# A change to a kernel

A Trainium2 kernel in Tile for eight cores. Each change is traced through the code before it is run; then its result is given, and at the end why.

## The inputs

From the reference program:

~~~python
kernel_name = 'mk_flamingo_gated_d1_seqx_r4_ca9f71'
~~~

The reference program's inputs, by name, type and shape, before any split over the cores:

~~~text
x: bfloat16 [4, 512, 256]
ctx_512: bfloat16 [4, 1601, 128]
g_xattn: bfloat16 [1]
g_ffn: bfloat16 [1]
L0_xattn_Wk: bfloat16 [256, 256]
L0_xattn_bk: bfloat16 [256]
L0_xattn_Wq: bfloat16 [256, 256]
L0_xattn_bq: bfloat16 [256]
L0_xattn_Wv: bfloat16 [256, 256]
L0_xattn_bv: bfloat16 [256]
L0_xattn_Wck: bfloat16 [128, 256]
L0_xattn_bck: bfloat16 [256]
L0_xattn_Wcq: bfloat16 [256, 256]
L0_xattn_bcq: bfloat16 [256]
L0_xattn_Wcv: bfloat16 [128, 256]
L0_xattn_bcv: bfloat16 [256]
L0_xattn_Wp: bfloat16 [256, 256]
L0_xattn_bp: bfloat16 [256]
L0_ffn_sg: bfloat16 [704, 256]
L0_ffn_su: bfloat16 [704, 256]
L0_ffn_sd: bfloat16 [256, 704]
L0_ffn_rg: bfloat16 [7, 704, 256]
L0_ffn_ru: bfloat16 [7, 704, 256]
L0_ffn_rd: bfloat16 [7, 256, 704]
L0_ffn_wr: bfloat16 [7, 256]
L0_ffn_rb: bfloat16 [7]
~~~

## The kernel

This version passes the check below.

~~~python
from concourse import mybir
import concourse.bass as bass
from concourse.masks import make_identity
from concourse.kernels.custom_comms.mesh import tile_mesh_allgather_device
BF = mybir.dt.bfloat16
F32 = mybir.dt.float32
F16 = mybir.dt.float16
U32 = mybir.dt.uint32
I32 = mybir.dt.int32
AF = mybir.ActivationFunctionType
OP = mybir.AluOpType
PSUM = bass.MemoryType.PSUM
T = 512
C = 256
CC = 128
S = 1601
NCH = 13
SP = NCH * 128
NEG = -1.0e30
S_LOW, S_HIGH = 1.0e-25, 1.0e30
I = 704
E = 7
EPS = 1e-5
WIDE = 272
MOFF = [0, 128, 256, 384, 512, 576]
def input_shard_spec():
    b = ("core_a", "core_b")
    return {"x": (b, None, None), "ctx_512": (b, None, None)}
def kernel(tc, ins, outs):
    nc = tc.nc
    v, sc, gp, te, sy = nc.vector, nc.scalar, nc.gpsimd, nc.tensor, nc.sync
    x = ins["x"][0]
    ctx = ins["ctx_512"][0]
    W = {k[9:]: a[:] for k, a in ins.items() if k.startswith("L0_xattn_")}
    Fw = {k[7:]: a[:] for k, a in ins.items() if k.startswith("L0_ffn_")}
    out = outs[0][:]
    par_v = nc.vector.partition_id() % 2
    import contextlib
    with contextlib.ExitStack() as st:
        def pool(name, bufs, space=None):
            kw = {"space": space} if space else {}
            return st.enter_context(tc.tile_pool(name=name, bufs=bufs, **kw))
        cp = pool("const", 1)
        wp = pool("work", 2)
        pp = pool("probs", 4)
        hp = pool("hid", 4)
        psS = pool("psS", 2, PSUM)
        psV = pool("psV", 1, PSUM)
        psG = pool("psG", 2, PSUM)
        psD = pool("psD", 1, PSUM)
        def ct(shape, dt, name):
            return cp.tile(shape, dt, name=name)
        flow = []
        def run(gen):
            for _ in gen:
                pass
        made = {}
        def once(shape, dt, name):
            if name not in made:
                made[name] = ct(shape, dt, name)
            return made[name]
        xp = ct([128, 2, 2, C], BF, "xp")
        sy.dma_start(out=xp[:], in_=x.rearrange("(a p two) c -> p a two c", two=2, p=128))
        ctxT = ct([128, 1, SP], BF, "ctxT")
        sy.dma_start(out=ctxT[:, :, 0:1600], in_=ctx[0:1600, :], transpose=True)
        v.memset(ctxT[:, :, 1600:SP], 0.0)
        sy.dma_start(out=ctxT[:, 0, 1600:1601], in_=ctx[1600:1601, :].rearrange("a c -> c a"))
        xa = ct([128, 4, C], BF, "xa")
        sy.dma_start(out=xa[:], in_=x.rearrange("(a p) c -> p a c", p=128))
        def load_w(eng, name, k):
            t = ct([128, k, C], BF, "w_" + name)
            eng.dma_start(out=t[:], in_=W[name].rearrange("(k p) o -> p k o", p=128))
            return t
        bcol = ct([128, 4, 2], BF, "bcol")
        def load_b(eng, i, n):
            eng.dma_start(out=bcol[:, i, :], in_=W[n].rearrange("(k p) -> p k", p=128))
        Wck = load_w(sc, "Wck", 1)
        Wcq = load_w(sc, "Wcq", 2)
        load_b(sc, 0, "bcq")
        Wcv = load_w(sc, "Wcv", 1)
        Wk = load_w(sy, "Wk", 2)
        Wv = load_w(sy, "Wv", 2)
        Wq = load_w(sy, "Wq", 2)
        Wp = load_w(sy, "Wp", 2)
        identf = ct([128, 128], F32, "identf")
        ident = ct([128, 128], F16, "ident")
        half = ct([128, 4], F32, "halfc")
        hm = ct([128, 8, 1], F16, "hm")
        hmf = ct([128, 8], F32, "hmf")
        m2 = ct([128, 2, 64], BF, "m2")
        mask = ct([128, 1, 64], BF, "mask")
        Vc = ct([128, NCH, 16, 17], F16, "Vc")
        Vs = ct([128, 4, 16, 17], F16, "Vs")
        pz = ct([128, 8, 128], BF, "pz")
        bcolf = ct([128, 4, 2], F32, "bcolf")
        xo = ct([128, 2, C], BF, "xo")
        ho = ct([128, 2, C], F16, "ho")
        hoT = ct([128, 2, 256], F16, "hoT")
        KcT = ct([128, 2, SP], F16, "KcT")
        Qc = ct([128, 2, 2, 8, 128], F16, "Qc")
        Qs = ct([128, 2, 2, 8, 128], F16, "Qs")
        gT, uT, dT = [], [], []
        for e in range(E + 1):
            g_s = Fw["sg"] if e == 0 else Fw["rg"][e - 1]
            u_s = Fw["su"] if e == 0 else Fw["ru"][e - 1]
            d_s = Fw["sd"] if e == 0 else Fw["rd"][e - 1]
            g = ct([128, 2, I], BF, f"gT{e}")
            u = ct([128, 2, I], BF, f"uT{e}")
            d = ct([128, 6, C], BF, f"dT{e}")
            sy.dma_start(out=g[:], in_=g_s, transpose=True)
            sy.dma_start(out=u[:], in_=u_s, transpose=True)
            sy.dma_start(out=d[:, 0:5, :], in_=d_s[:, 0:640], transpose=True)
            sy.dma_start(out=d[:, 5:6, :], in_=d_s[:, 576:704], transpose=True)
            gT.append(g)
            uT.append(u)
            dT.append(d)
        def rstd_of(var, n):
            r = wp.tile([128, n], F32, name="rstd")
            ve = wp.tile([128, n], F32, name="ve")
            v.tensor_scalar(ve[:], var, EPS, None, OP.add)
            gp.tensor_tensor(r[:], ve[:], half[:, 0:n], OP.pow)
            return r
        def layernorm(dst, src, n):
            mv = wp.tile([128, n, 2], F32, name=f"mv{n}")
            for i in range(n):
                bs = wp.tile([128, 6], F32, name="bs")
                v.bn_stats(bs[:], src[:, i, :])
                v.bn_aggr(mv[:, i, :], bs[:])
            r = rstd_of(mv[:, :, 1], n)
            for i in range(n):
                v.tensor_scalar(dst[:, i, :], src[:, i, :], mv[:, i, 0:1], r[:, i:i + 1],
                                OP.subtract, OP.mult)
        def mask_heads(eng, Q, g, a, qb, h0, h1):
            n = h1 - h0
            return eng.tensor_tensor(Q[:, g, a, h0:h1], qb[:, a:a + 1, :].to_broadcast([128, n, 128]),
                              hm[:, h0:h1].to_broadcast([128, n, 128]), OP.mult)
        def queries(Q, Wx, bi, g, pool=psG, tag="gu"):
            ps = pool.tile([128, 512], F32, name="psq", tag=tag)
            for k in range(2):
                te.matmul(ps[:, 0:256], lhsT=Wx[:, k, 128 * g:128 * g + 128], rhs=hoT[:, k, :],
                          start=(k == 0), stop=(k == 1))
            qb = wp.tile([128, 2, 128], F16, name="qb")
            v.tensor_scalar(qb[:, 0], ps[:, 0:128], bcolf[:, bi, g:g + 1], None, OP.add)
            mask_heads(v, Q, g, 0, qb, 0, 4)
            done = mask_heads(v, Q, g, 0, qb, 4, 8).ins
            v.tensor_scalar(qb[:, 1], ps[:, 128:256], bcolf[:, bi, g:g + 1], None, OP.add)
            mask_heads(gp, Q, g, 1, qb, 0, 8)
            return done
        def value_pair(j, eng):
            ps = psG.tile([128, 512], F32, name="psv", tag="gu")
            n = min(2, NCH - j)
            for i in range(n):
                te.matmul(ps[:, 256 * i:256 * i + 256], lhsT=ctxT[:, 0, 128 * (j + i):128 * (j + i) + 128],
                          rhs=Wcv[:, 0, :], start=True, stop=True)
            r = 65 if j == 12 else 128
            src = ps[0:r, 0:256 * n].rearrange("p (j h d) -> p (j h) d", j=n, h=16)
            dst = Vc[0:r, j:j + n, :, 0:16].rearrange("p j h d -> p (j h) d")
            if eng is sc:
                sc.copy(dst, src)
            else:
                v.tensor_copy(dst, src)
        ET = mybir.EngineType
        with tc.manual_schedule(engines={ET.DVE, ET.PE, ET.Pool, ET.Activation}):
            make_identity(nc, identf[:])
            gp.memset(hmf[:], 1.0)
            gp.affine_select(out=hmf[:], in_=hmf[:], compare_op=OP.is_ge, fill=0.0, base=0,
                             pattern=[[-16, 8]], channel_multiplier=1)
            gp.affine_select(out=hmf[:], in_=hmf[:], compare_op=OP.is_ge, fill=0.0, base=15,
                             pattern=[[16, 8]], channel_multiplier=-1)
            v.memset(half[:], -0.5)
            v.memset(m2[:], 1.0)
            gp.affine_select(out=m2[:], in_=m2[:], compare_op=OP.is_ge, fill=0.0, base=0,
                             pattern=[[1, 2], [2, 64]], channel_multiplier=-1)
            v.memset(Vc[:, 0:12, :, 16:17], 1.0)
            v.memset(Vc[:, 12, :, :], 0.0)
            v.memset(Vc[0:65, 12, :, 16:17], 1.0)
            v.memset(Vs[:, :, :, 16:17], 1.0)
            v.tensor_copy(ident[:], identf[:])
            v.tensor_copy(hm[:, :, 0], hmf[:])
            for j in range(0, SP, 1024):
                ps = psS.tile([128, 1024], F32, name="psk0", tag="s")
                n = min(1024, SP - j)
                for i in range(0, n, 512):
                    w = min(512, n - i)
                    te.matmul(ps[:, i:i + w], lhsT=Wck[:, 0, 0:128], rhs=ctxT[:, 0, j + i:j + i + w],
                              start=True, stop=True)
                sc.copy(KcT[:, 0, j:j + n], ps[:, 0:n])
            value_pair(0, sc)
            value_pair(2, sc)
            v.tensor_copy(xo[:].unsqueeze(2), xp[:, :, bass.ds(par_v, 1), :])
            layernorm(ho, xo, 2)
            pts = [psD.tile([128, 1024], F16, name="pt0", tag="d"), psV.tile([128, 1024], F16, name="pt1", tag="pv")]
            for i in range(2):
                for k in range(2):
                    te.transpose(pts[k][:, 128 * i:128 * i + 128], ho[:, i, 128 * k:128 * k + 128], ident[:])
            for k in range(2):
                v.tensor_copy(hoT[:, k, :], pts[k][:, 0:256])
            v.tensor_copy(bcolf[:, 0:1], bcol[:, 0:1])
            begun = queries(Qc, Wcq, 0, 0, psD, "d")
            value_pair(4, sc)
            v.memset(pz[:], 0.0)
        rest = tc.issue_after(begun)
        rest.__enter__()
        v.tensor_copy(mask[:], m2[:, bass.ds(par_v, 1), :])
        mk = ct([128, 2, 128], BF, "mk")
        v.memset(mk[:, 0, 64:128], 0.0)
        v.memset(mk[:, 1, 0:64], NEG)
        v.tensor_scalar(mk[:, 0, 0:64], mask[:, 0, :], 1.0, -NEG, OP.subtract, OP.mult)
        v.tensor_copy(mk[:, 1, 64:128], mk[:, 0, 0:64])
        identb = ct([128, 128], BF, "identb")
        v.tensor_copy(identb[:], identf[:])
        ones = ct([128, 128], BF, "ones")
        v.memset(ones[:], 1.0)
        iota8 = ct([128, 8], F32, "iota8")
        gp.iota(iota8[:], pattern=[[1, 8]], base=0, channel_multiplier=0,
                allow_small_or_imprecise_dtypes=True)
        def cross_keys():
            for j in range(0, SP, 512):
                n = min(512, SP - j)
                ps = psG.tile([128, 512], F32, name="psk", tag="gu")
                te.matmul(ps[:, 0:n], lhsT=Wck[:, 0, 128:256], rhs=ctxT[:, 0, j:j + n], start=True, stop=True)
                v.tensor_copy(KcT[:, 1, j:j + n], ps[:, 0:n])
                yield
        load_b(gp, 1, "bq")
        load_b(gp, 2, "bv")
        load_b(gp, 3, "bcv")
        brow = ct([128, C], BF, "brow")
        gp.dma_start(out=brow[:], in_=W["bp"].partition_broadcast(128))
        gts = ct([128, 2], BF, "gts")
        gp.dma_start(out=gts[:, 0:1], in_=ins["g_xattn"][:].partition_broadcast(128))
        gp.dma_start(out=gts[:, 1:2], in_=ins["g_ffn"][:].partition_broadcast(128))
        rbb = ct([128, E], BF, "rbb")
        gp.dma_start(out=rbb[:], in_=Fw["rb"].partition_broadcast(128))
        wr = ct([128, C], BF, "wr")
        gp.memset(wr[:], 0.0)
        gp.dma_start(out=wr[0:E, :], in_=Fw["wr"])
        KsT = ct([128, 2, 512], F16, "KsT")
        haT = ct([128, 2, 512], F16, "haT")
        tg = ct([128, 2], F32, "tg")
        tgq = ct([128, 1], F32, "tgq")
        tgh = ct([128, 1], F32, "tgh")
        xb = ct([128, 2, C], F32, "xb")
        wrT = ct([128, 2, 8], F32, "wrT")
        def self_keys(g):
            ps = psG.tile([128, 512], F32, name="psks", tag="gu")
            for k in range(2):
                te.matmul(ps[:], lhsT=Wk[:, k, 128 * g:128 * g + 128], rhs=haT[:, k, :],
                          start=(k == 0), stop=(k == 1))
            v.tensor_copy(KsT[:, g, :], ps[:])
        def setup():
            value_pair(6, v)
            yield
            ha = ct([128, 4, C], F16, "ha")
            layernorm(ha, xa, 4)
            value_pair(8, v)
            yield
            for k in range(2):
                pt = psG.tile([128, 1024], F16, name="pt", tag="gu")
                for i in range(4):
                    te.transpose(pt[:, 128 * i:128 * i + 128], ha[:, i, 128 * k:128 * k + 128], ident[:])
                v.tensor_copy(haT[:, k, :], pt[:, 0:512])
                yield
            v.tensor_copy(bcolf[:, 1:4], bcol[:, 1:4])
            queries(Qs, Wq, 1, 0)
            yield
            value_pair(10, v)
            yield
            self_keys(0)
            value_pair(12, v)
            yield
            for j in range(4):
                ps = psG.tile([128, 512], F32, name="psvs", tag="gu")
                for k in range(2):
                    te.matmul(ps[:, 0:256], lhsT=haT[:, k, 128 * j:128 * j + 128], rhs=Wv[:, k, :],
                              start=(k == 0), stop=(k == 1))
                v.tensor_copy(Vs[:, j, :, 0:16], ps[:, 0:256].rearrange("p (h d) -> p h d", h=16))
                yield
            queries(Qc, Wcq, 0, 1)
            yield
            for _ in cross_keys():
                yield
            queries(Qs, Wq, 1, 1)
            self_keys(1)
            yield
            sc.activation(tg[:], gts[:], AF.Tanh)
            v.tensor_scalar(tgq[:], tg[:, 1:2], 0.25, None, OP.mult)
            v.tensor_scalar(tgh[:], tg[:, 1:2], 0.5, None, OP.mult)
            bvs = ct([128, 2, 1], F16, "bvs")
            v.tensor_tensor(bvs[:], bcolf[:, 2, :].unsqueeze(2), bcolf[:, 3, :].unsqueeze(2), OP.add)
            bvr = ct([128, 2, 128], F16, "bvr")
            v.tensor_copy(bvr[:], bvs[:].to_broadcast([128, 2, 128]))
            psb = psD.tile([128, 512], F32, name="psb", tag="d")
            for k in range(2):
                te.matmul(psb[:, 0:256], lhsT=bvr[:, k, :], rhs=Wp[:, k, :], start=(k == 0), stop=(k == 1))
            bpf = ct([128, C], F32, "bpf")
            v.tensor_tensor(bpf[:], psb[:, 0:256], brow[:], OP.add)
            for a in range(2):
                v.scalar_tensor_tensor(xb[:, a, :], bpf[:], tg[:, 0:1], xo[:, a, :], OP.mult, OP.add)
            yield
            wrf = ct([128, C], F32, "wrf")
            v.tensor_copy(wrf[:], wr[:])
            pt = psD.tile([128, 512], F32, name="ptw", tag="d")
            for k in range(2):
                te.transpose(pt[:, 128 * k:128 * k + 128], wrf[:, 128 * k:128 * k + 128], identf[:])
            v.tensor_copy(wrT[:], pt[:, 0:256].rearrange("p (k t) -> p k t", k=2)[:, :, 0:8])
        def attention(between, finish):
            todo = []
            for a in range(2):
                for g in range(2):
                    blocks = [(0, j) for j in range(NCH)]
                    blocks[11:11] = [(1, j) for j in range(2 * a + 2)]
                    todo += [(a, g, s, j, i == 0, i == len(blocks) - 1) for i, (s, j) in enumerate(blocks)]
            fifo = []
            pvs = {}
            oks = {}
            yTs = {0: [], 1: []}
            for n in range(len(todo) + 2):
                if n < len(todo):
                    a, g, s, j, _, _ = todo[n]
                    K, Q = (KcT, Qc) if s == 0 else (KsT, Qs)
                    part = s == 1 and j == 2 * a + 1
                    diag = s == 1 and j >= 2 * a
                    ps = psS.tile([128, 1024], F32, name="pss", tag="s")
                    if part:
                        te.matmul(ps[:, 0:512], lhsT=K[:, g, 128 * j:128 * j + 128],
                                  rhs=Q[:, g, a, :, 64:128], start=True, stop=True)
                        P = pz
                        sc.activation(P[:, :, 64:128], ps[:, 0:512].rearrange("p (h q) -> p h q", h=8),
                                      AF.Exp, scale=0.25)
                        v.tensor_tensor(P[:, :, 64:128], P[:, :, 64:128], mask[:].to_broadcast([128, 8, 64]), OP.mult)
                    else:
                        for i in range(2):
                            te.matmul(ps[:, 512 * i:512 * i + 512], lhsT=K[:, g, 128 * j:128 * j + 128],
                                      rhs=Q[:, g, a, 4 * i:4 * i + 4, :], start=True, stop=True)
                        P = pp.tile([128, 8, 128], BF, name="P")
                        sc.activation(P[:], ps[:].rearrange("p (h q) -> p h q", h=8), AF.Exp, scale=0.25)
                        if diag:
                            v.tensor_tensor(P[:, :, 0:64], P[:, :, 0:64], mask[:].to_broadcast([128, 8, 64]), OP.mult)
                    fifo.append(P)
                if n >= 2:
                    a, g, s, j, first, last = todo[n - 2]
                    V = Vc if s == 0 else Vs
                    P = fifo.pop(0)
                    if first:
                        pvs[g] = psV.tile([128, 512], F32, name="pv", tag="pv")
                    pvv = pvs[g][:, 0:272].rearrange("p (s h d) -> p s h d", s=2, h=8)
                    for h in range(8):
                        te.matmul(pvv[:, s, h, :], lhsT=P[:, h, :], rhs=V[:, j, 8 * g + h, :],
                                  start=(first and h == 0), stop=(last and h == 7), skip_group_check=True)
                    if last:
                        sums = wp.tile([128, 2, 8, 1], F32, name="sums")
                        v.tensor_copy(sums[:], pvv[:, :, :, 16:17])
                        rc = wp.tile([128, 2, 8, 1], F32, name="rc")
                        v.reciprocal(rc[:], sums[:])
                        tr = normalise(a, g, pvv, rc, yTs[a])
                        next(tr)
                        if g == 0:
                            oks[a] = wp.tile([128, 2], F32, name="ok")
                        sm = wp.tile([128, 2, 8, 1], F32, name="sm")
                        v.tensor_scalar(sm[:], sums[:], S_LOW, None, OP.is_gt)
                        v.scalar_tensor_tensor(sm[:], sums[:], S_HIGH, sm[:], OP.is_lt, OP.mult)
                        v.tensor_reduce(oks[a][:, g:g + 1], sm[:].rearrange("p s h o -> p (s h o)"),
                                        mybir.AxisListType.X, OP.min)
                        flow.append(tr)
                        if g == 1:
                            flow.append(finish(a, yTs[a], oks[a]))
                if n < len(todo) + 1:
                    between(n)
        def flag_of(a, ok):
            okb = wp.tile([128, 2], BF, name="okb")
            v.tensor_copy(okb[:], ok[:])
            ps = psG.tile([128, 512], F32, name="psok", tag="gu")
            te.matmul(ps[:, 0:2], lhsT=ones[:], rhs=okb[:], start=True, stop=True)
            bad = ct([128, 2], I32, f"bad{a}")
            v.tensor_scalar(bad[:], ps[:, 0:2], 127.5, None, OP.is_lt)
            v.tensor_tensor(bad[:, 0:1], bad[:, 0:1], bad[:, 1:2], OP.max)
            return bad
        def normalise(a, g, pvv, rc, yT, pool=psD, tag="d"):
                yt = wp.tile([128, 2, 8, 16], F32, name="yt")
                v.tensor_tensor(yt[:], pvv[:, :, :, 0:16], rc[:].to_broadcast([128, 2, 8, 16]), OP.mult)
                y = wp.tile([128, 8, 16], F16, name="y")
                v.tensor_tensor(y[:], yt[:, 0], yt[:, 1], OP.add)
                yield
                pt = pool.tile([128, 1024], F16, name="pty", tag=tag)
                te.transpose(pt[:, 0:128], y[:].rearrange("p h d -> p (h d)"), ident[:])
                if len(yT) == g:
                    yT.append(ct([128, 128], F16, f"yT{a}{g}"))
                v.tensor_copy(yT[g][:], pt[:, 0:128])
        def safe_attention(a, yT):
            nself = 128 * (2 * a + 2)
            mb_ = wp.tile([128, 2, 512], F32, name="mb")
            gp.memset(mb_[:], 0.0)
            gp.affine_select(out=mb_[:], in_=mb_[:], compare_op=OP.is_ge, fill=NEG, base=256 * a,
                             pattern=[[1, 2], [-1, 512]], channel_multiplier=2)
            mq = wp.tile([128, 1, 512], F32, name="mq")
            v.tensor_copy(mq[:], mb_[:, bass.ds(par_v, 1), :])
            for g in range(2):
                mx = wp.tile([128, 2, 8, 4], F32, name="mx")
                v.memset(mx[:], 3.0 * NEG)
                for h in range(8):
                    for c, j in enumerate(range(0, 1600, 512)):
                        n = min(512, S - j)
                        ps = psG.tile([128, 512], F32, name="psm", tag="gu")
                        te.matmul(ps[:, 0:n], lhsT=Qc[:, g, a, h, :], rhs=KcT[:, g, j:j + n], start=True, stop=True)
                        v.tensor_reduce(mx[:, 0, h, c:c + 1], ps[:, 0:n], mybir.AxisListType.X, OP.max)
                    ps = psG.tile([128, 512], F32, name="psm", tag="gu")
                    te.matmul(ps[:, 0:nself], lhsT=Qs[:, g, a, h, :], rhs=KsT[:, g, 0:nself], start=True, stop=True)
                    ms = wp.tile([128, 512], F32, name="ms")
                    v.tensor_tensor(ms[:, 0:nself], ps[:, 0:nself], mq[:, 0, 0:nself], OP.add)
                    v.tensor_reduce(mx[:, 1, h, 0:1], ms[:, 0:nself], mybir.AxisListType.X, OP.max)
                m = wp.tile([128, 2, 8], F32, name="m")
                v.tensor_reduce(m[:], mx[:], mybir.AxisListType.X, OP.max)
                md = wp.tile([128, 2, 8, 128], BF, name="md")
                for s in range(2):
                    for h in range(8):
                        v.tensor_scalar(md[:, s, h, :], ident[:], m[:, s, h:h + 1], -1.0, OP.mult, OP.mult)
                pv = psD.tile([128, 512], F32, name="pvs", tag="d")
                pvv = pv[:, 0:272].rearrange("p (s h d) -> p s h d", s=2, h=8)
                blocks = [(0, j) for j in range(NCH)] + [(1, j) for j in range(2 * a + 2)]
                for bi, (s, j) in enumerate(blocks):
                    K, V, Q = (KcT, Vc, Qc) if s == 0 else (KsT, Vs, Qs)
                    diag = s == 1 and j >= 2 * a
                    ps = psS.tile([128, 1024], F32, name="pss", tag="s")
                    for i in range(2):
                        o = ps[:, 512 * i:512 * i + 512]
                        te.matmul(o, lhsT=K[:, g, 128 * j:128 * j + 128], rhs=Q[:, g, a, 4 * i:4 * i + 4, :],
                                  start=True, stop=False)
                        te.matmul(o, lhsT=ones[:], rhs=md[:, s, 4 * i:4 * i + 4, :], start=False, stop=not diag)
                        if diag:
                            d = j - 2 * a
                            te.matmul(o, lhsT=identb[:], rhs=mk[:, d:d + 1, :].to_broadcast([128, 4, 128]),
                                      start=False, stop=True)
                    P = pp.tile([128, 8, 128], BF, name="P")
                    sc.activation(P[:], ps[:].rearrange("p (h q) -> p h q", h=8), AF.Exp, scale=0.25)
                    for h in range(8):
                        te.matmul(pvv[:, s, h, :], lhsT=P[:, h, :], rhs=V[:, j, 8 * g + h, :],
                                  start=(bi == 0 and h == 0), stop=(bi == len(blocks) - 1 and h == 7),
                                  skip_group_check=True)
                rc = wp.tile([128, 2, 8, 1], F32, name="rc")
                v.reciprocal(rc[:], pvv[:, :, :, 16:17])
                run(normalise(a, g, pvv, rc, yT, psG, "gu"))
        res = [ct([128, WIDE], BF, "res0"), ct([128, C], BF, "res1")]
        def post(a, yT, st):
            ps = psD.tile([128, 512], F32, name="psp", tag="d")
            for k in range(2):
                te.matmul(ps[:, 0:256], lhsT=yT[k][:], rhs=Wp[:, k, :], start=(k == 0), stop=(k == 1))
            acc = once([128, 1, C], F32, f"acc{a}")
            v.scalar_tensor_tensor(acc[:, 0, :], ps[:, 0:256], tg[:, 0:1], xb[:, a, :], OP.mult, OP.add)
            mv = wp.tile([128, 2], F32, name="mv")
            bs = wp.tile([128, 6], F32, name="bs")
            v.bn_stats(bs[:], acc[:, 0, :])
            v.bn_aggr(mv[:], bs[:])
            r = rstd_of(mv[:, 1:2], 1)
            h2 = wp.tile([128, C], F16, name="h2")
            v.tensor_scalar(h2[:], acc[:, 0, :], mv[:, 0:1], r[:], OP.subtract, OP.mult)
            yield
            yield
            yield
            pt = psD.tile([128, 1024], F16, name="pth", tag="d")
            for k in range(2):
                te.transpose(pt[:, 128 * k:128 * k + 128], h2[:, 128 * k:128 * k + 128], ident[:])
            h2T = once([128, 2, 128], F16, f"h2T{a}")
            v.tensor_copy(h2T[:], pt[:, 0:256].rearrange("p (k t) -> p k t", k=2))
            st.update(acc=acc, h2T=h2T, mv=mv, r=r)
            yield
        def route(a, st, gate):
            acc, mv, r = st["acc"], st["mv"], st["r"]
            h2 = wp.tile([128, C], F32, name="h2f")
            v.tensor_scalar(h2[:], acc[:, 0, :], mv[:, 0:1], r[:], OP.subtract, OP.mult)
            yield
            pt = psD.tile([128, 512], F32, name="ptf", tag="d")
            for k in range(2):
                te.transpose(pt[:, 128 * k:128 * k + 128], h2[:, 128 * k:128 * k + 128], identf[:])
            h2Tf = wp.tile([128, 2, 128], F32, name="h2Tf")
            v.tensor_copy(h2Tf[:], pt[:, 0:256].rearrange("p (k t) -> p k t", k=2))
            yield
            ps = psD.tile([128, 512], F32, name="psl", tag="d")
            for k in range(2):
                te.matmul(ps[:, 0:8], lhsT=h2Tf[:, k, :], rhs=wrT[:, k, :], start=(k == 0), stop=(k == 1))
            lg = wp.tile([128, 8], F32, name="lg")
            v.memset(lg[:, 7:8], -3.0e38)
            v.tensor_tensor(lg[:, 0:E], ps[:, 0:E], rbb[:], OP.add)
            top = wp.tile([128, 8], F32, name="top")
            v.max(top[:], lg[:])
            ix = wp.tile([128, 8], U32, name="ix")
            v.max_index(ix[:], top[:], lg[:])
            ixf = wp.tile([128, 2], F32, name="ixf")
            v.tensor_copy(ixf[:], ix[:, 0:2])
            dl = wp.tile([128, 1], F32, name="dl")
            v.tensor_tensor(dl[:], top[:, 0:1], top[:, 1:2], OP.subtract)
            th = wp.tile([128, 1], F32, name="th")
            sc.activation(th[:], dl[:], AF.Tanh, scale=0.5)
            w2 = wp.tile([128, 2], F32, name="w2")
            v.tensor_scalar(w2[:, 0:1], th[:], 1.0, gate[:], OP.add, OP.mult)
            v.tensor_scalar(w2[:, 1:2], th[:], -1.0, gate[:], OP.mult, OP.mult)
            v.tensor_tensor(w2[:, 1:2], w2[:, 1:2], gate[:], OP.add)
            o1 = wp.tile([128, 8], F32, name="o1")
            v.tensor_scalar(o1[:], iota8[:], ixf[:, 0:1], w2[:, 0:1], OP.is_equal, OP.mult)
            o2 = wp.tile([128, 8], F32, name="o2")
            v.tensor_scalar(o2[:], iota8[:], ixf[:, 1:2], w2[:, 1:2], OP.is_equal, OP.mult)
            we = once([128, 8], F32, f"we{a}")
            st.update(we=we, routed=v.tensor_tensor(we[:], o1[:], o2[:], OP.add).ins)
            yield
        def ffn_early(a, acc, h2T, we, routed):
            for e in range(E + 1):
                with tc.issue_after(routed):
                    v.memset(dT[e][0:64, 5, :], 0.0)
                hb = hp.tile([128, 6, 128], BF, name="hb")
                for m in range(0, 6, 2):
                    gu = psG.tile([128, 2, 2, 128], F32, name="gu", tag="gu")
                    for q, wt in enumerate((gT[e], uT[e])):
                        for r in range(2):
                            o = MOFF[m + r]
                            for k in range(2):
                                te.matmul(gu[:, q, r, :], lhsT=wt[:, k, o:o + 128], rhs=h2T[:, k, :],
                                          start=(k == 0), stop=(k == 1))
                    t = hp.tile([128, 2, 128], BF, name="t")
                    sc.activation(t[:], gu[:, 0], AF.Tanh, scale=0.5)
                    p = hp.tile([128, 2, 128], BF, name="p")
                    v.scalar_tensor_tensor(p[:], t[:], 1.0, gu[:, 0], OP.add, OP.mult)
                    v.tensor_tensor(hb[:, m:m + 2, :], p[:], gu[:, 1], OP.mult)
                    yield
                dn = psD.tile([128, 512], F32, name="dn", tag="d")
                for m in range(6):
                    te.matmul(dn[:, 0:256], lhsT=hb[:, m, :], rhs=dT[e][:, m, :], start=(m == 0), stop=(m == 5))
                w = tgh[:] if e == 0 else we[:, e - 1:e]
                dst = res[a][:, 0:C] if e == E else acc[:, 0, :]
                v.scalar_tensor_tensor(dst, dn[:, 0:256], w, acc[:, 0, :], OP.mult, OP.add)
                yield
        def ffn_late(a, acc, h2T, we):
            def down(e, hb):
                dn = (psD if e % 2 else psV).tile([128, 512], F32, name="dnb", tag="d" if e % 2 else "pv")
                for m in range(6):
                    te.matmul(dn[:, 0:256], lhsT=hb[:, m, :], rhs=dT[e][:, m, :], start=(m == 0), stop=(m == 5))
                    if m == 2:
                        yield
                w = tg[:, 1:2] if e == 0 else we[:, e - 1:e]
                dst = res[a][:, 0:C] if e == E else acc[:, 0, :]
                v.scalar_tensor_tensor(dst, dn[:, 0:256], w, acc[:, 0, :], OP.mult, OP.add)
                yield
            prev = iter(())
            for e in range(E + 1):
                hb = hp.tile([128, 6, 128], BF, name="hb")
                for m in range(0, 6, 3):
                    gu = psS.tile([128, 2, 4, 128], F32, name="gub", tag="s")
                    for q, wt in enumerate((gT[e], uT[e])):
                        for r in range(3):
                            o = MOFF[m + r]
                            for k in range(2):
                                te.matmul(gu[:, q, r, :], lhsT=wt[:, k, o:o + 128], rhs=h2T[:, k, :],
                                          start=(k == 0), stop=(k == 1))
                    t = hp.tile([128, 3, 128], BF, name="tb")
                    sc.activation(t[:], gu[:, 0, 0:3], AF.Silu)
                    v.tensor_tensor(hb[:, m:m + 3, :], t[:], gu[:, 1, 0:3], OP.mult)
                    next(prev, None)
                prev = down(e, hb)
            for _ in prev:
                pass
        ov = out.rearrange("b (a p two) c -> a p b (two c)", two=2, p=128)
        def share(a, name):
            every = ct([128, 8, WIDE if a == 0 else C], BF, f"every{a}{name}")
            tile_mesh_allgather_device(tc, every[:], res[a][:], "R p f -> S p R f",
                                       replica_groups=[list(range(8))])
            if a == 0:
                o4 = out.rearrange("b (a p two) c -> a p b two c", two=2, p=128)[0]
                for b in range(4):
                    (sy if b % 2 else sc).dma_start(out=o4[:, b], in_=every[:, 2 * b:2 * b + 2, 0:C])
            else:
                ev = every[:].rearrange("p (b two) c -> p b (two c)", two=2)
                sy.dma_start(out=ov[a, :, 0:2], in_=ev[:, 0:2])
                sc.dma_start(out=ov[a, :, 2:4], in_=ev[:, 2:4])
            return every
        pieces = setup()
        for _ in range(4):
            next(pieces)
        rest.__exit__(None, None, None)
        state = {}
        def finish(a, yT, ok):
            st = state[a] = {"y": yT}
            if a == 0:
                run(pieces)
            for _ in post(a, yT, st):
                yield
                if a == 1:
                    next(state["early"], None)
            if a == 1:
                run(state["early"])
            st["bad"] = flag_of(a, ok)
            yield
            yield from route(a, st, tgh if a else tgq)
            if a == 0:
                v.tensor_copy(res[0][:, C:WIDE], st["bad"][:, 0:1].to_broadcast([128, WIDE - C]))
                state["early"] = ffn_early(0, st["acc"], st["h2T"], st["we"], st["routed"])
        def between(n):
            if flow:
                if next(flow[0], None) is None and not flow[0].gi_frame:
                    flow.pop(0)
            if 0 not in state:
                next(pieces, None)
                if n < 8:
                    next(pieces, None)
            elif "early" in state and n % 8:
                next(state["early"], None)
        attention(between, finish)
        for gen in flow:
            run(gen)
        badA, yA = state[0]["bad"], state[0]["y"]
        badB, yB = state[1]["bad"], state[1]["y"]
        acc, h2T, we, routed = (state[1][k] for k in ("acc", "h2T", "we", "routed"))
        bad = ct([128, 2], I32, "bad")
        v.tensor_tensor(bad[:, 0:1], badA[:, 0:1], badB[:, 0:1], OP.max)
        with tc.issue_after(routed):
            again = share(0, "first")
        anyA = ct([128, 1], F32, "anyA")
        v.tensor_reduce(anyA[:], again[:, :, C:C + 1].rearrange("p r o -> p (r o)"), mybir.AxisListType.X, OP.max)
        v.tensor_copy(bad[:, 1:2], anyA[:])
        flags = [nc.values_load(bad[0:1, i:i + 1], min_val=0, max_val=1,
                                skip_runtime_bounds_check_because="a comparison's 0 or 1") for i in range(2)]
        with tc.manual_schedule(engines={mybir.EngineType.PE}):
            ffn_late(1, acc, h2T, we)
        with tc.If(flags[0] > 0):
            for a, y in ((0, yA), (1, yB)):
                safe_attention(a, y)
                st = {}
                run(post(a, y, st))
                run(route(a, st, tgh))
                ffn_late(a, st["acc"], st["h2T"], st["we"])
        with tc.If(flags[1] > 0):
            share(0, "again")
        share(1, "first")
~~~

## The check

Each version is built for the chip and then run in the instruction-level simulator with its race detector on. The run must end, and the outputs must be finite and agree with the reference within bounds. A version can fail by a data race, a semaphore race, a deadlock, NaN or inf, wrong values, a read of memory that it has not written, or a refusal by the build. The simulator fills memory that was never written with NaN and refuses most reads of bytes that still belong to an earlier tile. Tile gives a tile its slot at its first write; tiles of one tag take their slots in the order in which the code first writes them, while other ready work may be reordered; a deadlock over slots is found when the kernel is built.

## Change 1, to the kernel above

~~~diff
--- before.py
+++ after.py
@@ -106,11 +106,16 @@
             d_s = Fw["sd"] if e == 0 else Fw["rd"][e - 1]
             g = ct([128, 2, I], BF, f"gT{e}")
             u = ct([128, 2, I], BF, f"uT{e}")
-            d = ct([128, 6, C], BF, f"dT{e}")
+            d = ct([128, 5, C], BF, f"dT{e}")
             sy.dma_start(out=g[:], in_=g_s, transpose=True)
             sy.dma_start(out=u[:], in_=u_s, transpose=True)
             sy.dma_start(out=d[:, 0:5, :], in_=d_s[:, 0:640], transpose=True)
-            sy.dma_start(out=d[:, 5:6, :], in_=d_s[:, 576:704], transpose=True)
+            if e == 0:
+                dT5 = ct([128, E + 1, C], BF, "dT5")
+                sy.dma_start(out=dT5[:, 0:1, :], in_=d_s[:, 576:704], transpose=True)
+            if e == 1:
+                sy.dma_start(out=dT5[:, 1:E + 1, :].rearrange("p e c -> p (e c)").unsqueeze(1),
+                             in_=Fw["rd"].rearrange("e c i -> (e c) i")[:, 576:704], transpose=True)
             gT.append(g)
             uT.append(u)
             dT.append(d)
@@ -142,7 +147,7 @@
             qb = wp.tile([128, 2, 128], F16, name="qb")
             v.tensor_scalar(qb[:, 0], ps[:, 0:128], bcolf[:, bi, g:g + 1], None, OP.add)
             mask_heads(v, Q, g, 0, qb, 0, 4)
-            done = mask_heads(v, Q, g, 0, qb, 4, 8).ins
+            done = mask_heads(v if Q is Qc and g == 0 else gp, Q, g, 0, qb, 4, 8).ins
             v.tensor_scalar(qb[:, 1], ps[:, 128:256], bcolf[:, bi, g:g + 1], None, OP.add)
             mask_heads(gp, Q, g, 1, qb, 0, 8)
             return done
@@ -502,9 +507,9 @@
             st.update(we=we, routed=v.tensor_tensor(we[:], o1[:], o2[:], OP.add).ins)
             yield
         def ffn_early(a, acc, h2T, we, routed):
+            with tc.issue_after(routed):
+                v.memset(dT5[0:64], 0.0)
             for e in range(E + 1):
-                with tc.issue_after(routed):
-                    v.memset(dT[e][0:64, 5, :], 0.0)
                 hb = hp.tile([128, 6, 128], BF, name="hb")
                 for m in range(0, 6, 2):
                     gu = psG.tile([128, 2, 2, 128], F32, name="gu", tag="gu")
@@ -522,7 +527,7 @@
                     yield
                 dn = psD.tile([128, 512], F32, name="dn", tag="d")
                 for m in range(6):
-                    te.matmul(dn[:, 0:256], lhsT=hb[:, m, :], rhs=dT[e][:, m, :], start=(m == 0), stop=(m == 5))
+                    te.matmul(dn[:, 0:256], lhsT=hb[:, m, :], rhs=dT[e][:, m, :] if m < 5 else dT5[:, e, :], start=(m == 0), stop=(m == 5))
                 w = tgh[:] if e == 0 else we[:, e - 1:e]
                 dst = res[a][:, 0:C] if e == E else acc[:, 0, :]
                 v.scalar_tensor_tensor(dst, dn[:, 0:256], w, acc[:, 0, :], OP.mult, OP.add)
@@ -531,7 +536,7 @@
             def down(e, hb):
                 dn = (psD if e % 2 else psV).tile([128, 512], F32, name="dnb", tag="d" if e % 2 else "pv")
                 for m in range(6):
-                    te.matmul(dn[:, 0:256], lhsT=hb[:, m, :], rhs=dT[e][:, m, :], start=(m == 0), stop=(m == 5))
+                    te.matmul(dn[:, 0:256], lhsT=hb[:, m, :], rhs=dT[e][:, m, :] if m < 5 else dT5[:, e, :], start=(m == 0), stop=(m == 5))
                     if m == 2:
                         yield
                 w = tg[:, 1:2] if e == 0 else we[:, e - 1:e]
~~~

### Trace

1. The hunks, in order.
 - Weight loading: `d` shrinks from `[128, 6, C]` to `[128, 5, C]`. A new const tile `dT5`, `[128, E + 1, C]` = [128, 8, 256] BF, takes the sixth chunk of every expert through two transposing DMAs on `sy`, at e = 0 and e = 1.
 - `queries`: the second half mask (heads 4 to 8) goes to `gp` except for `Qc` with g = 0.
 - `ffn_early`: one `v.memset(dT5[0:64], 0.0)` replaces eight per-expert memsets.
 - `ffn_early` and `down`: for m = 5 the moving operand is `dT5[:, e, :]`, otherwise `dT[e][:, m, :]`.

2. Does the merged transpose put the right bytes in place? `Fw["rd"]` is indexed `[e - 1]` to a [256, 704] matrix, so it is [7, 256, 704]. `rearrange("e c i -> (e c) i")` merges two dims with strides 256·704 and 704 into 1792 rows of stride 704. The slice `[:, 576:704]` gives [1792, 128]. The destination `dT5[:, 1:E + 1, :]` flattens to 7·256 = 1792 contiguous elements per partition, and `unsqueeze(1)` makes it [128, 1, 1792].
 Row r = 256(e−1)+c lands at chunk e, column c, partition p = i − 576. For e = 1, r runs 0 to 255; for e = 4, 768 to 1023; for e = 7, 1536 to 1791. That matches `dT5[:, e, :]`. Chunk 0 comes from `sd` at e = 0. The form equals that of `ctxT[:, :, 0:1600]` with 1600 rows, and 1792 is also a multiple of 16. The dtype has 2 bytes, the destination is SBUF, and the issuer is `sy` (HWDGE), as the Trainium skill's DMA page requires for a transpose. Chunk 1 starts 512 bytes into the row, a multiple of 32. The indexing closes.

3. Does `d[:, 0:5, :]` still fit? `d_s[:, 0:640]` yields five chunks of 128, and the tile now has exactly five. Readers use m < 5 only. In bounds.

4. Is the zeroing equivalent? `MOFF[5]` = 576 and chunk 4 covers 512 to 639, so chunk 5 repeats 576 to 639 in partitions 0 to 63. `v.memset(dT5[0:64], 0.0)` clears those partitions for all eight experts, traced before the first matmul of `ffn_early`. `ffn_late` is traced later and inherits the zeros. The `with tc.issue_after(routed)` block closes before any yield, and `routed` is a DVE instruction, as the memset is. Tile orders the memset after both DMAs and before the reading matmuls, since all go through one tile. No race here.

5. Is the mask on GpSimd legal, and does `begun` keep its engine? The operands `qb`, `hm` and `Q` are all SBUF F16, so the PSUM ban on GpSimd is not touched. The call `queries(Qc, Wcq, 0, 0, psD, "d")` satisfies `Q is Qc and g == 0`, so `done` stays on DVE and `issue_after(begun)` still holds DVE work. The other three calls discard the return value. The two GpSimd mask instructions write disjoint head or `a` ranges of Q and each core works on its own 16 partitions. Closes.

6. The new name: is `"dT5"` free? `dT5 = ct([128, E + 1, C], BF, "dT5")` runs at e = 0. The same loop runs `d = ct([128, 5, C], BF, f"dT{e}")` for e = 0..7, since `range(E + 1)` is `range(8)`. The names are dT0, dT1, dT2, dT3, dT4, **dT5**, dT6, dT7. At e = 5 the string is `"dT5"`, identical to the new tile's name.

7. Does a shared name mean a shared slot? `ct` is `return cp.tile(shape, dt, name=name)` with no tag, and `cp = pool("const", 1)` has one buffer per tag. Tiles with the same tag share the `bufs` slots, and without a tag the name is the default.
 Could the default instead be something common to the call site in `ct`? Then `xp`, `ctxT`, `xa` and all later const tiles would share one slot. `ctxT` and `Wck` feed the same matmul, so the passing kernel could not exist. Could every call instead get a fresh tag despite the name? Then `wp.tile(..., name="rstd")` and `pp.tile([128, 8, 128], BF, name="P")` would not rotate: P is made in most of the score blocks, 2 KiB per partition each. The count in `attention` alone: two a × two g × 13 cross blocks plus 2·2 + 2·4 = 12 self blocks is 64 blocks, less the 4 `part` ones, so 60 tiles, and four slots each would be 480 KiB, above the 224 KiB partition. The name is therefore the tag. The helper `once` with its `made` dictionary also exists to avoid calling `ct` twice with one name.

8. What do two tiles of tag dT5 in one slot do? The slot is sized to the larger, 8·256·2 = 4096 bytes per partition. The first writer in code order is `sy.dma_start(out=dT5[:, 0:1, :], ...)` at e = 0, so the bulk tile takes the slot. The next is `sy.dma_start(out=d[:, 0:5, :], in_=d_s[:, 0:640], transpose=True)` at e = 5, the first write of the second tile. It needs the slot, so it waits for the release of the bulk tile, and a release depends on all accessors of that tile.

9. Who accesses the bulk tile? The two DMAs, the memset in `ffn_early`, and the m = 5 matmul of each e = 0..7 in `ffn_early`, in `ffn_late(1, ...)`, and in the `tc.If(flags[0] > 0)` block. Python variables stay distinct: `dT[5]` is the e = 5 tile and `dT5` is the bulk one, so no reader reaches the wrong object by name.

10. Does the release ever come? In `ffn_early`, expert 5's down product reads `dT[5][:, 0, :]` to `dT[5][:, 4, :]`, which needs the e = 5 DMA. That DMA needs the release. The release needs, among others, the same accumulation group's last matmul `dT5[:, 5, :]` at m = 5, which follows m = 0..4 in one `dn` group, and also experts 6 and 7, whose results chain through `acc`. So the DMA waits on matmuls that wait on the DMA: a cycle, and no reordering breaks it, since the release includes `ffn_late` too.
 In addition, the later `sy` transposes for e = 6 and 7 stand behind that DMA in the code, though the cycle does not need them.

11. Could it surface as a space refusal or stale read first? Space barely moves: eight tiles drop 512 bytes each, and the new one adds 4096, or less with the sharing. A stale read would require the slot to change hands while the bulk tile is live, which the release dependence prevents.

12. Weighing: the transpose layout, the zeroing and the GpSimd masks all hold. The name `"dT5"` collides with `f"dT{e}"` at e = 5 in a one-buffer pool, and the second tile can never obtain its slot. This is certain on every schedule and is met while the kernel is being built, so the forecast is a slot deadlock.

Verdict before the run: it deadlocks (chance of passing: 4 in 100).

### Result

The version deadlocked.

~~~text
concourse.bass_interp.DeadlockException: Deadlock detected!
Tile dT5_196 (needed by I-199, InstDmaTransposeAnt from kernel.py::112) is waiting for a slot of tag 'dT5' (without tag= or offset=, a tile's tag is its name) of pool 'const' (bufs=1); all of that tag's slots are held by dT5_167.
If the tiles on a line above must be live at the same time, raise bufs= for their tag or give some of them another tag.
Core 0, ins I-1729, InstMatmult from kernel.py::530 deadlocked waiting for instruction I-199, InstDmaTransposeAnt from kernel.py::112 to complete in instruction I-1729
Core 0, ins I-1730, InstMatmult from kernel.py::530 deadlocked waiting for instruction I-199, InstDmaTransposeAnt from kernel.py::112 to complete in instruction I-1730
Core 0, ins I-1730, InstMatmult from kernel.py::530 deadlocked waiting for instruction I-1729, InstMatmult from kernel.py::530 to start in instruction I-1730
Core 0, ins I-1731, InstMatmult from kernel.py::530 deadlocked waiting for instruction I-1730, InstMatmult from kernel.py::530 to start in instruction I-1731
Core 0, ins I-1734, InstMatmult from kernel.py::530 deadlocked waiting for ins
~~~

## Trying a fix

Steps 6 to 10 of the trace found this fault. The message's tag 'dT5' in pool 'const' (bufs=1) is the shared name: dT5_167 is the bulk tile, dT5_196 the expert tile at e = 5, I-199 its transposing DMA, and I-1729 a matmul that waits for I-199.

~~~diff
--- before.py
+++ after.py
@@ -112,5 +112,5 @@
             sy.dma_start(out=d[:, 0:5, :], in_=d_s[:, 0:640], transpose=True)
             if e == 0:
-                dT5 = ct([128, E + 1, C], BF, "dT5")
+                dT5 = ct([128, E + 1, C], BF, "dTlast")
                 sy.dma_start(out=dT5[:, 0:1, :], in_=d_s[:, 576:704], transpose=True)
             if e == 1:
~~~

The name "dTlast" equals no string that f"dT{e}" gives and no other printed name, so both tiles hold slots of their own and the DMA at e = 5 waits for no release. The bulk tile's 4096 bytes per partition equal the eight 512-byte cuts, so the space total stays that of the passing kernel. What remains unproven is the merged transpose of 1792 rows, the single memset and the masks moved to GpSimd, which the deadlock hid; all traced as sound. Chance of passing: 88 in 100.

The patched version passed the check.

The run confirms that a tag of its own for the bulk tile removes the deadlock; the patched version was not run on a chip. The patch cures the fault, adds no order and gives up no part of the change: the bulk tile, the single memset and the GpSimd masks stay. No other place needs mending. These hunks passed together, so no run proves one of them alone.

## Why change 1 failed

The deciding rule comes from the message: without `tag=` or `offset=`, a tile's tag is its name, and `cp = pool("const", 1)` gives one slot per tag. Before the change, `f"dT{e}"` was the only source of names made of dT and a digit, and it gave each once. Every expert's down weights therefore had a slot of their own, and none of those transposes had to wait for a release.

On a chip. The build stops while the instructions are being ordered, so no program exists and nothing reaches a chip.

The trace in hindsight. The forecast was right. Steps 6 and 7 decided it: the two equal names, then the tag taken from the name. The message confirms the rule that step 7 argued by counting, and steps 8 to 10 hold with it. Recounted: in `attention` 64 blocks less 4 is 60 tiles, 480 KiB at four slots of 2 KiB; 1792 rows; 4096 bytes.

The patched version keeps the merged transpose, the single memset and the GpSimd masks, so the closures of steps 2, 4 and 5 stand under the check as a whole, though no run tested one of them alone.

To carry over. When a change adds a tile to a pool whose tags are the tile names, compare its name with every other name in that pool, including those that a format string produces over its whole loop range. Equal names share the slots of one tag; this deadlocks only where a later tile needs a slot whose release itself waits on that later tile, as here with one buffer and two tiles that must be live together.
